# A change to a kernel

A Trainium2 kernel in Tile for eight cores. Each change is traced through the code before it is run; then its result is given, and at the end why.

## The inputs

From the reference program:

~~~python
kernel_name = 'mk_conv_preact_d1_conv_nchw256_e681e6'
_drawn_inputs = setup_float32
def setup_float32(seed: int = 0):
    np.random.seed(seed)
    _w = jnp.asarray
    def _rec_inputs():
        import jax
        import jax.numpy as jnp
        _gk = jax.random.key(0)
        x = 1.508e-05 + 1 * jax.random.normal(jax.random.fold_in(_gk, 1), (4, 256, 256, 256), jnp.float32)
        return x
    x = _rec_inputs()
    def _L0_conv_setup():
        import jax, jax.numpy as jnp
        import numpy as np
        N = 4
        C = 256
        H = 256
        W = 256
        P = 32
        W_GRAD = 0.5
        W_ACT = 0.5
        PROP = 0.5
        def _grad_mag(x):
            n, c, h, w = x.shape
            xf = x.reshape(n * c, 1, h, w)
            gx = jnp.array([[[[-1.0, 0.0, 1.0]]]], dtype=x.dtype)
            gy = jnp.array([[[[-1.0], [0.0], [1.0]]]], dtype=x.dtype)
            dn = ('NCHW', 'OIHW', 'NCHW')
            ex = jax.lax.conv_general_dilated(xf, gx, (1, 1), ((0, 0), (1, 1)), dimension_numbers=dn)
            ey = jax.lax.conv_general_dilated(xf, gy, (1, 1), ((1, 1), (0, 0)), dimension_numbers=dn)
            return (jnp.abs(ex) + jnp.abs(ey)).reshape(n, c, h, w)
        key = jax.random.key(0)
        x = jax.random.normal(key, (N, C, H, W), dtype=jnp.float32)
        return {'x': x}
    _L0_conv_all = _L0_conv_setup()
    _L0_conv_in = {k: v for k, v in _L0_conv_all.items() if k in ()}
    del _L0_conv_all
    return {
        "x": x,
    }
def setup_float32(seed=0):
    import zlib
    import numpy as np
    out = dict(_drawn_inputs(seed))
    spreads = {}
    factors = {}
    for name, (base, spread) in spreads.items():
        noise = np.random.default_rng([zlib.crc32(name.encode()), seed]).standard_normal(out[name].shape)
        drawn = base * np.exp(spread * noise) if base else spread * noise
        out[name] = jnp.asarray(drawn.astype(out[name].dtype))
    for name, factor in factors.items():
        out[name] = (out[name] * factor).astype(out[name].dtype)
    return out
def setup_inputs():
    return {k: jnp.asarray(v).astype(jnp.bfloat16) for k, v in setup_float32(0).items()}
~~~

## The kernel

This version passes the check below.

~~~python
from contextlib import ExitStack
import numpy as np
from concourse import mybir, bass
from concourse.libnrt import get_dma_mask_from_physical, PhysicalAddress, logical_to_physical_core_id
BF = mybir.dt.bfloat16
F32 = mybir.dt.float32
OP = mybir.AluOpType
AF = mybir.ActivationFunctionType
AX = mybir.AxisListType
ET = mybir.EngineType
N, C, H, W = 4, 256, 256, 256
NCORE = 8
SLOTS = 4
NRING = 3
NWARM = 12
NEL = 8 * H * W
TINY = -1e-37
def input_shard_spec():
    return {}
def _consts():
    p = np.arange(128)
    c, hs = p // 16, p % 16
    h2, c2, pr2 = p // 64, (p // 8) % 8, p % 8
    cols = {}
    m64 = np.arange(64)
    pair = ((c[:, None] == m64 // 8) & ((hs // 2)[:, None] == m64 % 8)).astype(np.float32)
    cols["pair"] = pair
    cols["pos"] = 0.5 * pair
    cols["neg"] = -0.5 * pair
    cols["sht"] = ((p[:, None] == p[None, :] - 1) & (hs[None, :] != 0)).astype(np.float32)
    cols["shb"] = ((p[:, None] == p[None, :] + 1) & (hs[None, :] != 15)).astype(np.float32)
    nb1 = sum(v.shape[1] for v in cols.values())
    for h in range(2):
        cols[f"exp{h}"] = (
            (h2[:, None] == h) & (c2[:, None] == c[None, :]) & (pr2[:, None] == (hs // 2)[None, :])
        ).astype(np.float32)
    cols["idx"] = np.broadcast_to(np.arange(256, dtype=np.float32), (128, 256)).copy()
    nb = sum(v.shape[1] for v in cols.values())
    cols["edge"] = np.stack([hs == 0, hs == 15], 1).astype(np.float32)
    cols["dsel"] = ((h2 * 8 + c2)[:, None] == np.arange(16)[None, :]).astype(np.float32)
    cols["prsel"] = (pr2[:, None] == np.arange(8)[None, :]).astype(np.float32)
    cols["rep8"] = ((p[:, None] < 8) & (p[:, None] == pr2[None, :])).astype(np.float32)
    eye = np.eye(128, dtype=np.float32)
    cols["i25"], cols["ihp"], cols["ihn"] = -2.5 * eye, 0.5 * eye, -0.5 * eye
    k8 = np.arange(8)
    cols["cvec"] = np.broadcast_to(1024.0 + 32.0 * ((k8 == 0) | (k8 == 7)), (128, 8)).astype(np.float32)
    off, o = {}, 0
    for k, v in cols.items():
        off[k] = (o, o + v.shape[1])
        o += v.shape[1]
    arr = np.concatenate(list(cols.values()), 1).astype(np.float32)
    cab = np.zeros((8, 128, 2), np.float32)
    for r in range(8):
        for q in range(2):
            cab[r, :, q] = 32 * r + 16 * q + 8 * h2 + c2
    return arr, off, nb1, nb, cab
def kernel(tc, ins, outs):
    nc = tc.nc
    x, out = ins["x"], outs[0]
    groups = [list(range(8))]
    arr, off, nb1, nb, cab = _consts()
    bfa = arr[:, :nb].astype(mybir.dt.np(BF))
    cbt = nc.inline_tensor(np.ascontiguousarray(bfa[:, :nb1]), name="cbt")
    cbt2 = nc.inline_tensor(np.ascontiguousarray(bfa[:, nb1:]), name="cbt2")
    cft = nc.inline_tensor(np.ascontiguousarray(arr[:, nb:]), name="cft")
    cabt = nc.inline_tensor(cab, name="cabt")
    pid = nc.sync.partition_id()
    with ExitStack() as es:
        P = lambda name, bufs: es.enter_context(tc.sbuf_pool(name=name, bufs=bufs))
        PS = lambda name, bufs: es.enter_context(tc.psum_pool(name=name, bufs=bufs))
        cp = P("cp", 1)
        xp = P("xp", 8)
        mp = P("mp", 2)
        rp = P("rp", NRING)
        gp_ = P("gp", 1)
        sp = P("sp", 2)
        kp = P("kp", 2)
        psA, psX, psM, psR = PS("psA", 2), PS("psX", 2), PS("psM", 2), PS("psR", 2)
        es.enter_context(tc.manual_schedule())
        def load(n, s):
            xt = xp.tile([128, 16, W], BF, name="xt")
            nc.sync.dma_start(
                out=xt[:].rearrange("p r w -> p (r w)"),
                in_=x[n, bass.ds(pid * 32 + 8 * s, 8)].rearrange("c (hs r) w -> (c hs) (r w)", r=16),
                cond=None if n < 2 else (pid != 0),
            )
            return xt
        junk = cp.tile([128, 16 * W], BF, name="junk")
        nc.gpsimd.memset(junk[:, 0:512], 1.0)
        inv = cp.tile([128, 128], F32, name="inv")
        nc.gpsimd.memset(inv[:], 1.0 / NEL)
        warm = cp.tile([128, 1], F32, name="warm")
        nc.scalar.activation(warm[:], inv[:, 0:1], AF.Sqrt)
        cb = cp.tile([128, nb1], BF, name="cb")
        nc.scalar.dma_start(out=cb[:], in_=cbt[:, :])
        xts = {0: [load(0, s) for s in range(4)]}
        cf = cp.tile([128, arr.shape[1] - nb], F32, name="cf")
        nc.sync.dma_start(out=cf[:], in_=cft[:, :])
        xts[1] = [load(1, s) for s in range(2)]
        cb2 = cp.tile([128, nb - nb1], BF, name="cb2")
        nc.sync.dma_start(out=cb2[:], in_=cbt2[:, :])
        cabs = cp.tile([128, 2], F32, name="cabs")
        nc.sync.dma_start(out=cabs[:], in_=cabt[bass.ds(pid, 1), :, :].rearrange("a p q -> (a p) q"))
        xts[1] += [load(1, s) for s in range(2, 4)]
        B = lambda k: cb[:, off[k][0]:off[k][1]] if off[k][1] <= nb1 else cb2[:, off[k][0] - nb1:off[k][1] - nb1]
        Fc = lambda k: cf[:, off[k][0] - nb:off[k][1] - nb]
        wps = psR.tile([128, 2, 256], F32, name="R")
        for i in range(NWARM):
            nc.tensor.matmul(wps[0:64], junk[:, 0:64], junk[:, 0:512], start=True, stop=True)
        tie = cp.tile([128, 2, 256], BF, name="tie")
        sums = []
        for q in range(2):
            t = cp.tile([128, 4], F32, name=f"sums{q}")
            nc.gpsimd.memset(t[:], 0.0)
            sums.append(t)
        def mmseq(seq):
            for o, wk, r, st, sp_ in seq:
                nc.tensor.matmul(o, B(wk), r, start=st, stop=sp_, skip_group_check=True)
        def zipped(a, b):
            r = []
            for i in range(max(len(a), len(b))):
                r += a[i:i + 1] + b[i:i + 1]
            mmseq(r)
        def scores(n):
            st = {"sv": []}
            mine = kp.tile([8, 2, 128], F32, name="mine")
            pr = []
            for q in range(2):
                pr.append(dict(
                    acc=psA.tile([128, 2, W], F32, name="acc"), xs=psX.tile([128, 2, W], F32, name="xs"),
                    xsb=kp.tile([128, 2, W], F32, name="xsb"), sums=sums[q]))
            half = lambda s: (64 * (s % 2), 64 * (s % 2) + 64)
            def sq(s):
                nc.scalar.activation(junk[:], xts[n][s][:].rearrange("p r w -> p (r w)"), AF.Square,
                                     accum_out=pr[s // 2]["sums"][:, 2 + s % 2:3 + s % 2])
            def xc(s):
                lo, hi = half(s)
                d = pr[s // 2]
                nc.scalar.activation(d["xsb"][lo:hi], d["xs"][lo:hi], AF.Copy, accum_out=d["sums"][lo:hi, s % 2:s % 2 + 1])
            def xs_mm(s):
                lo, hi = half(s)
                return [(pr[s // 2]["xs"][lo:hi], "pair", xts[n][s][:, 2 * j:2 * j + 2, :], j == 0, j == 7) for j in range(8)]
            def mx(s):
                xt = xts[n][s]
                t = mp.tile([128, 16, W], BF, name="m")
                nc.vector.tensor_tensor(t[:, :, 0:254], xt[:, :, 0:254], xt[:, :, 2:256], OP.max)
                lo, hi = half(s)
                A = pr[s // 2]["acc"][lo:hi]
                return [(A[:, :, 1:255], "pair", t[:, 2 * j:2 * j + 2, 0:254], j == 0, False) for j in range(8)]
            def my(s):
                xt = xts[n][s]
                t = mp.tile([128, 16, W], BF, name="m")
                nc.vector.tensor_tensor(t[:, 1:15, :], xt[:, 0:14, :], xt[:, 2:16, :], OP.max)
                lo, hi = half(s)
                A = pr[s // 2]["acc"][lo:hi]
                return [(A, "pair", t[:, 1 + 2 * j:3 + 2 * j, :], False, False) for j in range(7)]
            def stats_mm(q):
                d = pr[q]
                stp = psM.tile([128, 512], F32, name="psm")
                nc.tensor.matmul(stp[:, 0:4], inv[:], d["sums"][:], start=True, stop=True)
                d["stp"] = stp
            def stats(q):
                d = pr[q]
                mv = kp.tile([128, 4], F32, name="mv")
                nc.vector.tensor_copy(mv[:], d["stp"][:, 0:4])
                em = kp.tile([128, 2, 2], F32, name="em")
                nc.vector.tensor_tensor(em[:], mv[:, 0:2].unsqueeze(2).broadcast_to([128, 2, 2]),
                                        Fc("edge").unsqueeze(1).broadcast_to([128, 2, 2]), OP.mult)
                nv = kp.tile([128, 2], F32, name="nv")
                nc.vector.tensor_tensor(nv[:], mv[:, 0:2], mv[:, 0:2], OP.mult)
                nc.vector.tensor_tensor(nv[:], mv[:, 2:4], nv[:], OP.subtract)
                nc.vector.tensor_scalar(nv[:], nv[:], 0.0, 1e-5, OP.max, OP.add)
                d["mv"], d["em"], d["nv"] = mv, em, nv
            def shift(s):
                shp = psM.tile([128, 512], F32, name="psm")
                xt = xts[n][s]
                nc.tensor.matmul(shp[:, 0:256], B("sht"), xt[:, 15, :], start=True, stop=True)
                nc.tensor.matmul(shp[:, 256:512], B("shb"), xt[:, 0, :], start=True, stop=True)
                return shp
            def halo(s, shp):
                d = pr[s // 2]
                hal = sp.tile([128, 2, W], BF, name="hal")
                for e in range(2):
                    nc.scalar.activation(hal[:, e, :], shp[:, 256 * e:256 * e + 256], AF.Identity,
                                         bias=d["em"][:, s % 2, e:e + 1])
                return hal
            def sqrt(q):
                d = pr[q]
                sd = kp.tile([128, 2], F32, name="sd")
                nc.scalar.activation(sd[:], d["nv"][:], AF.Sqrt)
                d["sd"] = sd
            def ed(s, hal):
                xt = xts[n][s]
                t = sp.tile([128, 2, W], BF, name="ed")
                nc.vector.tensor_tensor(t[:], hal[:], xt[:, 1:15:13, :], OP.max)
                lo, hi = half(s)
                A = pr[s // 2]["acc"][lo:hi]
                return [(A, "pair", t[:], False, False), (A, "pos", xt[:, 0:16:15, :], False, False),
                        (A, "neg", hal[:], False, False)]
            def mm(s):
                xt = xts[n][s]
                t = mp.tile([128, 16, W], BF, name="m")
                nc.vector.tensor_scalar(t[:], xt[:], pr[s // 2]["mv"][:, s % 2:s % 2 + 1], None, OP.max)
                lo, hi = half(s)
                A = pr[s // 2]["acc"][lo:hi]
                return ([(A, "pair", t[:, 2 * j:2 * j + 2, :], False, False) for j in range(8)]
                        + [(A[:, :, 0:256:255], "pair", t[:, 2 * j:2 * j + 2, 1:255:253], False, j == 7) for j in range(8)])
            def patch_sums(q):
                A, xsb = pr[q]["acc"], pr[q]["xsb"]
                blk = lambda t: t[:].rearrange("p a (k w) -> p a k w", k=8)
                for o, wk, r in (
                    (A[:], "i25", xsb[:]),
                    (blk(A)[:, :, :, 0:32:31], "ihp", blk(xsb)[:, :, :, 0:32:31]),
                    (A[:, :, 32:225:32], "ihn", xsb[:, :, 31:224:32]),
                    (A[:, :, 31:224:32], "ihn", xsb[:, :, 32:225:32]),
                ):
                    nc.tensor.matmul(o, Fc(wk), r, start=False, stop=False, skip_group_check=True)
            def pretail(q):
                d = pr[q]
                mv = d["mv"]
                sv = kp.tile([128, 2, 4], F32, name=f"sv{q}")
                m16 = sp.tile([128, 2], BF, name="m16")
                nc.vector.tensor_copy(m16[:], mv[:, 0:2])
                nc.vector.reciprocal(sv[:, :, 0], d["sd"][:])
                nc.vector.scalar_tensor_tensor(sv[:, :, 1], mv[:, 0:2], -1.0, sv[:, :, 0], OP.mult, OP.mult)
                nc.vector.scalar_tensor_tensor(sv[:, :, 2], m16[:], -1.0, sv[:, :, 0], OP.mult, OP.mult)
                nc.vector.tensor_scalar(sv[:, :, 3], sv[:, :, 0], 2.0, None, OP.mult)
                st["sv"].append(sv)
                mP = kp.tile([128, 2], F32, name="mP")
                for h in range(2):
                    nc.vector.tensor_copy(mP[64 * h:64 * h + 64, :], sv[64 * h:64 * h + 64, h, 2:4])
                t1 = kp.tile([128, 8], F32, name="t1")
                nc.vector.tensor_scalar(t1[:], Fc("cvec"), mP[:, 0:1], None, OP.mult)
                d["t1"], d["mP"] = t1, mP
            def tail(q):
                d = pr[q]
                r1 = sp.tile([128, 8], F32, name="r1")
                nc.vector.tensor_reduce(r1[:], d["acc"][:].rearrange("p a (k w) -> p k a w", k=8), AX.XY, OP.add)
                S = kp.tile([128, 8], F32, name=f"S{q}")
                nc.vector.scalar_tensor_tensor(S[:], r1[:], d["mP"][:, 1:2], d["t1"][:], OP.mult, OP.add)
                st[f"S{q}"] = S
                rd = sp.tile([128, 16, 8], F32, name="rd")
                nc.vector.tensor_tensor(
                    rd[:], S[:].unsqueeze(1).broadcast_to([128, 16, 8]),
                    Fc("dsel").unsqueeze(2).broadcast_to([128, 16, 8]), OP.mult)
                gp = psM.tile([128, 512], F32, name="psm")
                nc.tensor.matmul(gp[0:8, 0:128], Fc("prsel"), rd[:].rearrange("p a b -> p (a b)"), start=True, stop=True)
                nc.scalar.copy(mine[:, q, :], gp[0:8, 0:128])
            sq(0)
            mmseq(xs_mm(0))
            xc(0)
            mmseq(mx(0))
            g = my(0)
            sq(1)
            zipped(xs_mm(1), g)
            xc(1)
            stats_mm(0)
            g = mx(1)
            sq_early = n > 0
            if sq_early:
                sq(2)
            zipped(xs_mm(2), g)
            mmseq(my(1))
            stats(0)
            sh0, sh1 = shift(0), shift(1)
            hal0, hal1 = halo(0, sh0), halo(1, sh1)
            sqrt(0)
            if not sq_early:
                sq(2)
            xc(2)
            sq(3)
            zipped(xs_mm(3), mx(2))
            xc(3)
            mmseq(my(2))
            patch_sums(0)
            g = ed(0, hal0)
            mmseq(g + mm(0))
            g = ed(1, hal1)
            mmseq(g + mm(1))
            pretail(0)
            mmseq(mx(3))
            stats_mm(1)
            mmseq(my(3))
            stats(1)
            sh2, sh3 = shift(2), shift(3)
            hal2, hal3 = halo(2, sh2), halo(3, sh3)
            sqrt(1)
            patch_sums(1)
            if n == 0:
                for q in range(2):
                    nc.vector.tensor_scalar(tie[:, q, :], B("idx"), cabs[:, q:q + 1], TINY, OP.is_lt, OP.mult)
            g = ed(2, hal2)
            mmseq(g + mm(2))
            g = ed(3, hal3)
            mmseq(g + mm(3))
            pretail(1)
            tail(0)
            tail(1)
            st["mine"] = mine
            return st
        def exchange(st):
            every = cp.tile([8, NCORE, 256], F32, name=f"every")
            with tc.collective(replica_groups=groups, shared_outs=[every[:]], sems=1) as cc:
                (rs,) = cc.sems
                inc = cc.remote_dma_broadcast_einops(
                    every[:], st["mine"][:].rearrange("p a b -> p (a b)"), remote_sem=rs, repeat="R p f -> S p R f")
                cc.wait_inc(rs, inc, acquire=[every[:]])
            st["every"] = every
        def apply(n, st):
            ev = st["every"][:].rearrange("p r (c k) -> p k (r c)", k=8)
            cnt = kp.tile([128, 2, 8], F32, name="cnt")
            jr = sp.tile([128, 256], BF, name="jr")
            mk = kp.tile([128, 2, 8], BF, name="mk")
            Rs = mp.tile([128, 8, 256], F32, name="m")
            def rank(q, k, src):
                nc.vector.scalar_tensor_tensor(jr[:], src, st[f"S{q}"][:, k:k + 1], tie[:, q, :],
                                               OP.subtract, OP.is_gt, accum_out=cnt[:, q, k:k + 1])
            def coef(q):
                sv = st["sv"][q]
                nc.vector.tensor_scalar(mk[:, q, :], cnt[:, q, :], 127.5, None, OP.is_lt)
                ep = psM.tile([128, 512], F32, name="psm")
                ab = kp.tile([128, 2, 2, 8], F32, name=f"ab{q}")
                for h in range(2):
                    nc.tensor.matmul(ep[:, 8 * h:8 * h + 8], B(f"exp{h}"), mk[:, q, :], start=True, stop=True)
                for h in range(2):
                    e = ep[:, 8 * h:8 * h + 8]
                    nc.vector.tensor_scalar(ab[:, h, 0, :], e, sv[:, h, 0:1], 1.0, OP.mult, OP.add)
                    nc.vector.tensor_scalar(ab[:, h, 1, :], e, sv[:, h, 1:2], None, OP.mult)
                return ab
            def affine(s, ab, act):
                xt, h = xts[n][s], s % 2
                for k in range(8):
                    v = xt[:, :, 32 * k:32 * k + 32]
                    if act:
                        nc.scalar.activation(v, v, AF.Identity, scale=ab[:, h, 0, k:k + 1], bias=ab[:, h, 1, k:k + 1])
                    else:
                        nc.vector.tensor_scalar(v, v, ab[:, h, 0, k:k + 1], ab[:, h, 1, k:k + 1], OP.mult, OP.add)
            for k2 in range(4):
                R = psR.tile([128, 2, 256], F32, name="R")
                nc.tensor.matmul(R[:], Fc("rep8")[0:8, :], ev[:, 2 * k2:2 * k2 + 2, :], start=True, stop=True)
                nc.scalar.copy(Rs[:, 2 * k2:2 * k2 + 2, :], R[:])
                for kk in range(2):
                    rank(0, 2 * k2 + kk, R[:, kk, :])
            ab = coef(0)
            affine(0, ab, False)
            affine(1, ab, True)
            for k in range(8):
                rank(1, k, Rs[:, k, :])
            ab = coef(1)
            affine(2, ab, False)
            affine(3, ab, False)
        def own_store(n, s):
            nc.sync.dma_start(
                out=out[n, 8 * s:8 * s + 8].rearrange("c (hs r) w -> (c hs) (r w)", r=16),
                in_=xts[n][s][:].rearrange("p r w -> p (r w)"), cond=(pid == 0))
        def round_(n, s, hf):
            recv = rp.tile([128, 7, 8 * W], BF, name="recv")
            src = xts[n][s]
            k = 8 * n + 2 * s + hf
            with tc.collective(replica_groups=groups, shared_outs=[recv[:]], sems=2,
                               alternate_barrier_sems=True, stream=f"ring{k % NRING}") as cc:
                rs, ls = cc.sems
                for arm in tc.SwitchCoreId([ET.Pool], n=128):
                    r = arm.logical % 8
                    base = arm.logical - r
                    if r == 0:
                        cc.wait_entry_barrier(synchronizes=[])
                        tot = sum(
                            bin(get_dma_mask_from_physical(logical_to_physical_core_id(base + t), int(arm))).count("1")
                            for t in range(1, 8))
                        cc.wait_inc(rs, tot, acquire=[recv[:]])
                    else:
                        tp = logical_to_physical_core_id(base)
                        pa = PhysicalAddress.from_phys(tp)
                        mask = get_dma_mask_from_physical(int(arm), tp)
                        piece = src[:, 8 * hf:8 * hf + 8, :]
                        cc.remote_dma(
                            recv[:, r - 1, :], piece.rearrange("p r w -> p (r w)"),
                            remote_sem=rs, local_sem=ls, pid=pa.pnc, routing_id=pa.rid, dma_engine_mask=mask)
                        cc.wait_inc(ls, bin(mask).count("1"), acquire_for_writing=[piece],
                                    block_collective=k >= 8 * N - 4)
            ov = out[n].rearrange("(r s c) (hs f rr) w -> r s f (c hs) (rr w)", r=8, s=4, hs=16, f=2)
            nc.sync.dma_start(
                out=ov[1:8, s, hf].rearrange("r p e -> p r e"), in_=recv[:], cond=(pid == 0))
        def stage(n, s):
            stg = gp_.tile([128, 16 * W], BF, name="stg")
            nc.sync.dma_start(out=stg[:], in_=x[n, 8 * s:8 * s + 8].rearrange("c (hs r) w -> (c hs) (r w)", r=16),
                              cond=(pid == 1 + s % 3))
            return stg
        def feed(n, s, stg):
            xt = xts[n][s]
            with tc.collective(replica_groups=groups, shared_outs=[xt[:]], sems=1,
                               alternate_barrier_sems=True, stream="feed") as cc:
                (rs,) = cc.sems
                for arm in tc.SwitchCoreId([ET.Pool], n=128):
                    r = arm.logical % 8
                    base = arm.logical - r
                    f = 1 + s % 3
                    if r == f:
                        tp = logical_to_physical_core_id(base)
                        pa = PhysicalAddress.from_phys(tp)
                        cc.remote_dma(xt[:].rearrange("p r w -> p (r w)"), stg[:], remote_sem=rs,
                                      pid=pa.pnc, routing_id=pa.rid,
                                      dma_engine_mask=get_dma_mask_from_physical(int(arm), tp))
                    else:
                        cc.wait_entry_barrier(synchronizes=[])
                        if r == 0:
                            mask = get_dma_mask_from_physical(logical_to_physical_core_id(base + f), int(arm))
                            cc.wait_inc(rs, bin(mask).count("1"), acquire=[xt[:]])
        sts = {0: scores(0)}
        exchange(sts[0])
        apply(0, sts[0])
        sts[1] = scores(1)
        due = None
        for s in range(SLOTS):
            own_store(0, s)
        for n in range(N):
            for s in range(SLOTS):
                if n:
                    own_store(n, s)
                round_(n, s, 0)
                round_(n, s, 1)
                nxt = None
                if n + 2 < N:
                    xts.setdefault(n + 2, []).append(load(n + 2, s))
                if due:
                    feed(*due)
                    if due[1] == SLOTS - 1:
                        sts[due[0]] = scores(due[0])
                    due = None
                if n + 2 < N:
                    due = (n + 2, s, stage(n + 2, s))
                if s == 2 and n + 1 < N:
                    exchange(sts[n + 1])
                    apply(n + 1, sts[n + 1])
~~~

## The check

Each version is built for the chip and then run in the instruction-level simulator with its race detector on. The run must end, and the outputs must be finite and agree with the reference within bounds. A version can fail by a data race, a semaphore race, a deadlock, NaN or inf, wrong values, a read of memory that it has not written, or a refusal by the build. The simulator fills memory that was never written with NaN and refuses most reads of bytes that still belong to an earlier tile. Tile gives a tile its slot at its first write; tiles of one tag take their slots in the order in which the code first writes them, while other ready work may be reordered; a deadlock over slots is found when the kernel is built.

## Change 1, to the kernel above

~~~diff
--- before.py
+++ after.py
@@ -11,7 +11,8 @@
 N, C, H, W = 4, 256, 256, 256
 NCORE = 8
 SLOTS = 4
-NRING = 3
+NB = 5
+STEPS = 16 * N
 NWARM = 12
 NEL = 8 * H * W
 TINY = -1e-37
@@ -69,16 +70,23 @@
         P = lambda name, bufs: es.enter_context(tc.sbuf_pool(name=name, bufs=bufs))
         PS = lambda name, bufs: es.enter_context(tc.psum_pool(name=name, bufs=bufs))
         cp = P("cp", 1)
-        xp = P("xp", 8)
         mp = P("mp", 2)
-        rp = P("rp", NRING)
         gp_ = P("gp", 1)
         sp = P("sp", 2)
         kp = P("kp", 2)
-        psA, psX, psM, psR = PS("psA", 2), PS("psX", 2), PS("psM", 2), PS("psR", 2)
+        psA, psX, psM = PS("psA", 2), PS("psX", 4), PS("psM", 2)
         es.enter_context(tc.manual_schedule())
+        X = [[cp.tile([128, 16, W], BF, name=f"x{b}{s}") for s in range(SLOTS)] for b in range(2)]
+        recv = [cp.tile([128, 7, 4 * W], BF, name=f"recv{b}") for b in range(NB)]
+        every = [cp.tile([8, NCORE, 256], F32, name=f"every{b}") for b in range(2)]
+        cc = es.enter_context(tc.collective(
+            replica_groups=groups, sems=2 * NB + N + 3 + 1 + SLOTS,
+            shared_outs=[t[:] for t in recv + every + X[0] + X[1]]))
+        slots = list(cc.sems)
+        take = lambda k: [slots.pop(0) for _ in range(k)]
+        data, cred, exs, sent, csent, fed = take(NB), take(NB), take(N), take(3), take(1)[0], take(SLOTS)
         def load(n, s):
-            xt = xp.tile([128, 16, W], BF, name="xt")
+            xt = X[n % 2][s]
             nc.sync.dma_start(
                 out=xt[:].rearrange("p r w -> p (r w)"),
                 in_=x[n, bass.ds(pid * 32 + 8 * s, 8)].rearrange("c (hs r) w -> (c hs) (r w)", r=16),
@@ -104,7 +112,7 @@
         xts[1] += [load(1, s) for s in range(2, 4)]
         B = lambda k: cb[:, off[k][0]:off[k][1]] if off[k][1] <= nb1 else cb2[:, off[k][0] - nb1:off[k][1] - nb1]
         Fc = lambda k: cf[:, off[k][0] - nb:off[k][1] - nb]
-        wps = psR.tile([128, 2, 256], F32, name="R")
+        wps = psX.tile([128, 2, W], F32, name="X")
         for i in range(NWARM):
             nc.tensor.matmul(wps[0:64], junk[:, 0:64], junk[:, 0:512], start=True, stop=True)
         tie = cp.tile([128, 2, 256], BF, name="tie")
@@ -127,7 +135,7 @@
             pr = []
             for q in range(2):
                 pr.append(dict(
-                    acc=psA.tile([128, 2, W], F32, name="acc"), xs=psX.tile([128, 2, W], F32, name="xs"),
+                    acc=psA.tile([128, 2, W], F32, name="acc"), xs=[None, None],
                     xsb=kp.tile([128, 2, W], F32, name="xsb"), sums=sums[q]))
             half = lambda s: (64 * (s % 2), 64 * (s % 2) + 64)
             def sq(s):
@@ -136,10 +144,12 @@
             def xc(s):
                 lo, hi = half(s)
                 d = pr[s // 2]
-                nc.scalar.activation(d["xsb"][lo:hi], d["xs"][lo:hi], AF.Copy, accum_out=d["sums"][lo:hi, s % 2:s % 2 + 1])
+                nc.scalar.activation(d["xsb"][lo:hi], d["xs"][s % 2][lo:hi], AF.Copy, accum_out=d["sums"][lo:hi, s % 2:s % 2 + 1])
             def xs_mm(s):
                 lo, hi = half(s)
-                return [(pr[s // 2]["xs"][lo:hi], "pair", xts[n][s][:, 2 * j:2 * j + 2, :], j == 0, j == 7) for j in range(8)]
+                t = psX.tile([128, 2, W], F32, name="X")
+                pr[s // 2]["xs"][s % 2] = t
+                return [(t[lo:hi], "pair", xts[n][s][:, 2 * j:2 * j + 2, :], j == 0, j == 7) for j in range(8)]
             def mx(s):
                 xt = xts[n][s]
                 t = mp.tile([128, 16, W], BF, name="m")
@@ -254,22 +264,19 @@
             sq(1)
             zipped(xs_mm(1), g)
             xc(1)
-            stats_mm(0)
             g = mx(1)
-            sq_early = n > 0
-            if sq_early:
-                sq(2)
+            sq(2)
             zipped(xs_mm(2), g)
             mmseq(my(1))
+            stats_mm(0)
+            sh0, sh1 = shift(0), shift(1)
+            g = mx(2)
             stats(0)
-            sh0, sh1 = shift(0), shift(1)
             hal0, hal1 = halo(0, sh0), halo(1, sh1)
             sqrt(0)
-            if not sq_early:
-                sq(2)
             xc(2)
             sq(3)
-            zipped(xs_mm(3), mx(2))
+            zipped(xs_mm(3), g)
             xc(3)
             mmseq(my(2))
             patch_sums(0)
@@ -278,13 +285,13 @@
             g = ed(1, hal1)
             mmseq(g + mm(1))
             pretail(0)
+            stats_mm(1)
+            sh2, sh3 = shift(2), shift(3)
             mmseq(mx(3))
-            stats_mm(1)
-            mmseq(my(3))
             stats(1)
-            sh2, sh3 = shift(2), shift(3)
             hal2, hal3 = halo(2, sh2), halo(3, sh3)
             sqrt(1)
+            mmseq(my(3))
             patch_sums(1)
             if n == 0:
                 for q in range(2):
@@ -296,22 +303,23 @@
             pretail(1)
             tail(0)
             tail(1)
+            if n == 0:
+                for i in range(NWARM):
+                    wp = psX.tile([128, 2, W], F32, name="X") if i == 0 else wp
+                    nc.tensor.matmul(wp[0:64], junk[:, 0:64], junk[:, 0:512], start=True, stop=True)
             st["mine"] = mine
             return st
-        def exchange(st):
-            every = cp.tile([8, NCORE, 256], F32, name=f"every")
-            with tc.collective(replica_groups=groups, shared_outs=[every[:]], sems=1) as cc:
-                (rs,) = cc.sems
-                inc = cc.remote_dma_broadcast_einops(
-                    every[:], st["mine"][:].rearrange("p a b -> p (a b)"), remote_sem=rs, repeat="R p f -> S p R f")
-                cc.wait_inc(rs, inc, acquire=[every[:]])
-            st["every"] = every
+        def exchange(n, st):
+            ev = every[n % 2]
+            inc = cc.remote_dma_broadcast_einops(
+                ev[:], st["mine"][:].rearrange("p a b -> p (a b)"), remote_sem=exs[n], repeat="R p f -> S p R f")
+            cc.wait_inc(exs[n], inc, acquire=[ev[:]])
+            st["every"] = ev
         def apply(n, st):
             ev = st["every"][:].rearrange("p r (c k) -> p k (r c)", k=8)
             cnt = kp.tile([128, 2, 8], F32, name="cnt")
             jr = sp.tile([128, 256], BF, name="jr")
             mk = kp.tile([128, 2, 8], BF, name="mk")
-            Rs = mp.tile([128, 8, 256], F32, name="m")
             def rank(q, k, src):
                 nc.vector.scalar_tensor_tensor(jr[:], src, st[f"S{q}"][:, k:k + 1], tie[:, q, :],
                                                OP.subtract, OP.is_gt, accum_out=cnt[:, q, k:k + 1])
@@ -327,109 +335,109 @@
                     nc.vector.tensor_scalar(ab[:, h, 0, :], e, sv[:, h, 0:1], 1.0, OP.mult, OP.add)
                     nc.vector.tensor_scalar(ab[:, h, 1, :], e, sv[:, h, 1:2], None, OP.mult)
                 return ab
-            def affine(s, ab, act):
+            def affine(s, ab, ks, act):
                 xt, h = xts[n][s], s % 2
-                for k in range(8):
+                for k in ks:
                     v = xt[:, :, 32 * k:32 * k + 32]
                     if act:
                         nc.scalar.activation(v, v, AF.Identity, scale=ab[:, h, 0, k:k + 1], bias=ab[:, h, 1, k:k + 1])
                     else:
                         nc.vector.tensor_scalar(v, v, ab[:, h, 0, k:k + 1], ab[:, h, 1, k:k + 1], OP.mult, OP.add)
+            Rt = []
             for k2 in range(4):
-                R = psR.tile([128, 2, 256], F32, name="R")
+                R = psX.tile([128, 2, W], F32, name="X")
                 nc.tensor.matmul(R[:], Fc("rep8")[0:8, :], ev[:, 2 * k2:2 * k2 + 2, :], start=True, stop=True)
-                nc.scalar.copy(Rs[:, 2 * k2:2 * k2 + 2, :], R[:])
-                for kk in range(2):
-                    rank(0, 2 * k2 + kk, R[:, kk, :])
-            ab = coef(0)
-            affine(0, ab, False)
-            affine(1, ab, True)
-            for k in range(8):
-                rank(1, k, Rs[:, k, :])
-            ab = coef(1)
-            affine(2, ab, False)
-            affine(3, ab, False)
+                Rt.append(R)
+            for q in range(2):
+                for k in range(8):
+                    rank(q, k, Rt[k // 2][:, k % 2, :])
+                ab = coef(q)
+                for s, cut in ((2 * q, 6), (2 * q + 1, 3)):
+                    affine(s, ab, range(cut), False)
+                    affine(s, ab, range(cut, 8), True)
         def own_store(n, s):
             nc.sync.dma_start(
                 out=out[n, 8 * s:8 * s + 8].rearrange("c (hs r) w -> (c hs) (r w)", r=16),
                 in_=xts[n][s][:].rearrange("p r w -> p (r w)"), cond=(pid == 0))
-        def round_(n, s, hf):
-            recv = rp.tile([128, 7, 8 * W], BF, name="recv")
-            src = xts[n][s]
-            k = 8 * n + 2 * s + hf
-            with tc.collective(replica_groups=groups, shared_outs=[recv[:]], sems=2,
-                               alternate_barrier_sems=True, stream=f"ring{k % NRING}") as cc:
-                rs, ls = cc.sems
-                for arm in tc.SwitchCoreId([ET.Pool], n=128):
-                    r = arm.logical % 8
-                    base = arm.logical - r
-                    if r == 0:
+        def target(arm, base, to):
+            tp = logical_to_physical_core_id(base + to)
+            pa = PhysicalAddress.from_phys(tp)
+            return dict(pid=pa.pnc, routing_id=pa.rid), get_dma_mask_from_physical(int(arm), tp)
+        bits = lambda m: [i for i in range(16) if m >> i & 1]
+        piece = lambda k: xts[k // 16][k // 4 % 4][:, 4 * (k % 4):4 * (k % 4) + 4, :]
+        def step(k, feed=None):
+            b = k % NB
+            for arm in tc.SwitchCoreId([ET.Pool], n=128):
+                r = arm.logical % 8
+                base = arm.logical - r
+                if r == 0:
+                    if k >= NB:
+                        rel = [recv[b][:]] + ([X[feed[0] % 2][feed[1]][:]] if feed else [])
+                        for t in range(1, 8):
+                            to, mask = target(arm, base, t)
+                            cc.remote_sem_update(cred[b], **to, dma_engine_mask=1 << bits(mask)[t % len(bits(mask))],
+                                                 release=rel, local_sem=csent)
+                    else:
                         cc.wait_entry_barrier(synchronizes=[])
-                        tot = sum(
-                            bin(get_dma_mask_from_physical(logical_to_physical_core_id(base + t), int(arm))).count("1")
-                            for t in range(1, 8))
-                        cc.wait_inc(rs, tot, acquire=[recv[:]])
-                    else:
-                        tp = logical_to_physical_core_id(base)
-                        pa = PhysicalAddress.from_phys(tp)
-                        mask = get_dma_mask_from_physical(int(arm), tp)
-                        piece = src[:, 8 * hf:8 * hf + 8, :]
-                        cc.remote_dma(
-                            recv[:, r - 1, :], piece.rearrange("p r w -> p (r w)"),
-                            remote_sem=rs, local_sem=ls, pid=pa.pnc, routing_id=pa.rid, dma_engine_mask=mask)
-                        cc.wait_inc(ls, bin(mask).count("1"), acquire_for_writing=[piece],
-                                    block_collective=k >= 8 * N - 4)
-            ov = out[n].rearrange("(r s c) (hs f rr) w -> r s f (c hs) (rr w)", r=8, s=4, hs=16, f=2)
+                    tot = sum(len(bits(get_dma_mask_from_physical(logical_to_physical_core_id(base + t), int(arm))))
+                              for t in range(1, 8))
+                    cc.wait_inc(data[b], tot, acquire=[recv[b][:]])
+                    if feed:
+                        mask = get_dma_mask_from_physical(logical_to_physical_core_id(base + 1), int(arm))
+                        cc.wait_inc(fed[feed[1]], len(bits(mask)), acquire=[X[feed[0] % 2][feed[1]][:]])
+                else:
+                    to, mask = target(arm, base, 0)
+                    if k >= 3:
+                        cc.wait_inc(sent[k % 3], len(bits(mask)), block_collective=True)
+                        nc.gpsimd.keepalive_nop([nc.gpsimd.lower_ap(piece(k - 3))])
+                    if k >= NB:
+                        cc.wait_inc(cred[b], 1, block_collective=True)
+                    cc.remote_dma(recv[b][:, r - 1, :], piece(k).rearrange("p r w -> p (r w)"), remote_sem=data[b],
+                                  local_sem=sent[k % 3], dma_engine_mask=mask, **to)
+                    if feed and r == 1:
+                        cc.remote_dma(X[feed[0] % 2][feed[1]][:].rearrange("p r w -> p (r w)"), feed[2][:],
+                                      remote_sem=fed[feed[1]], dma_engine_mask=mask, **to)
+            n, s, qt = k // 16, k // 4 % 4, k % 4
+            ov = out[n].rearrange("(r s c) (hs f rr) w -> r s f (c hs) (rr w)", r=8, s=4, hs=16, f=4)
             nc.sync.dma_start(
-                out=ov[1:8, s, hf].rearrange("r p e -> p r e"), in_=recv[:], cond=(pid == 0))
+                out=ov[1:8, s, qt].rearrange("r p e -> p r e"), in_=recv[b][:], cond=(pid == 0))
         def stage(n, s):
             stg = gp_.tile([128, 16 * W], BF, name="stg")
             nc.sync.dma_start(out=stg[:], in_=x[n, 8 * s:8 * s + 8].rearrange("c (hs r) w -> (c hs) (r w)", r=16),
-                              cond=(pid == 1 + s % 3))
-            return stg
-        def feed(n, s, stg):
-            xt = xts[n][s]
-            with tc.collective(replica_groups=groups, shared_outs=[xt[:]], sems=1,
-                               alternate_barrier_sems=True, stream="feed") as cc:
-                (rs,) = cc.sems
-                for arm in tc.SwitchCoreId([ET.Pool], n=128):
-                    r = arm.logical % 8
-                    base = arm.logical - r
-                    f = 1 + s % 3
-                    if r == f:
-                        tp = logical_to_physical_core_id(base)
-                        pa = PhysicalAddress.from_phys(tp)
-                        cc.remote_dma(xt[:].rearrange("p r w -> p (r w)"), stg[:], remote_sem=rs,
-                                      pid=pa.pnc, routing_id=pa.rid,
-                                      dma_engine_mask=get_dma_mask_from_physical(int(arm), tp))
-                    else:
-                        cc.wait_entry_barrier(synchronizes=[])
-                        if r == 0:
-                            mask = get_dma_mask_from_physical(logical_to_physical_core_id(base + f), int(arm))
-                            cc.wait_inc(rs, bin(mask).count("1"), acquire=[xt[:]])
+                              cond=(pid == 1))
+            return (n, s, stg)
         sts = {0: scores(0)}
-        exchange(sts[0])
+        exchange(0, sts[0])
         apply(0, sts[0])
         sts[1] = scores(1)
-        due = None
         for s in range(SLOTS):
             own_store(0, s)
-        for n in range(N):
-            for s in range(SLOTS):
-                if n:
-                    own_store(n, s)
-                round_(n, s, 0)
-                round_(n, s, 1)
-                nxt = None
-                if n + 2 < N:
-                    xts.setdefault(n + 2, []).append(load(n + 2, s))
-                if due:
-                    feed(*due)
-                    if due[1] == SLOTS - 1:
-                        sts[due[0]] = scores(due[0])
-                    due = None
-                if n + 2 < N:
-                    due = (n + 2, s, stage(n + 2, s))
-                if s == 2 and n + 1 < N:
-                    exchange(sts[n + 1])
-                    apply(n + 1, sts[n + 1])
+        staged = stage(2, 0)
+        for k in range(STEPS):
+            n, s, qt = k // 16, k // 4 % 4, k % 4
+            if n and qt == 0:
+                own_store(n, s)
+            j = (k - 8) // 4
+            feed = None
+            if k >= 8 and qt == 0 and j < 8:
+                feed = staged
+            step(k, feed)
+            if feed:
+                staged = stage(2 + (j + 1) // 4, (j + 1) % 4) if j < 7 else None
+                if j % 4 == 3:
+                    sts[2 + j // 4] = scores(2 + j // 4)
+            i = (k - 6) // 4
+            if k >= 6 and qt == 2 and i < 8:
+                xts.setdefault(2 + i // 4, []).append(load(2 + i // 4, i % 4))
+            if k % 16 == 10 and n + 1 < N:
+                exchange(n + 1, sts[n + 1])
+                apply(n + 1, sts[n + 1])
+        for arm in tc.SwitchCoreId([ET.Pool], n=128):
+            r = arm.logical % 8
+            base = arm.logical - r
+            if r == 0:
+                cc.wait_inc(csent, 7 * (STEPS - NB), block_collective=True)
+            else:
+                mask = target(arm, base, 0)[1]
+                for k in range(STEPS - 3, STEPS):
+                    cc.wait_inc(sent[k % 3], len(bits(mask)), block_collective=True)
~~~

### Trace

1. Hunks in order.
 - Constants: `NRING` goes; `NB = 5` and `STEPS = 64` come.
 - Pools: `xp`, `rp` and `psR` go, and `psX` grows to 4. Fixed `X` (8 tiles), `recv` (5) and `every` (2) come, with one collective holding all semaphores.
 - `load` writes `X[n % 2][s]`.
 - The warmup tile and each `xs_mm` take tag `X`.
 - `scores`: `stats_mm`, `shift`, `mx` and `my` are moved; `sq(2)` is always early; a second warmup runs at n == 0.
 - `exchange` uses `every[n % 2]` and `exs[n]`.
 - `apply`: `Rs` goes, four R tiles stay in PSUM, and affine work is split by k.
 - `round_` and `feed` become `step`, with credits; only core 1 stages.
 - The main loop is rewritten and a drain is added.

2. Space. PSUM is psA 2 + psX 4 + psM 2 = 8 banks, exactly the eight of a partition. In SBUF, `X` is 8 x 8192, as `xp` was. `recv` was 3 x 28672 = 86016 and is 5 x 14336 = 71680. `every` grows by 8192. The net change is -6144 bytes. It fits.

3. Semaphore count: 2*5+4+3+1+4 = 22; the takes are 5+5+4+3+1+4 = 22. None is missing.

4. Tag `X`. The order is warmup b0, xs0 b1, xs1 b2, xs2 b3, xs3 b0, wp b1, then R0 b2, R1 b3, R2 b0, R3 b1. The earlier users (`xc` reads) precede. All four R stay live through both rank loops and exactly four slots exist. The next `scores` writes xs0 after the ranks of R0. No cycle arises.

5. Tag `psm`: `stats_mm(0)`, `shift(0)`, `shift(1)` make three tiles for two slots, and the stats read comes later in the text. Can this deadlock? `shift(1)` waits for the stp slot, freed by `tensor_copy(mv[:], d["stp"][:, 0:4])` on DVE. Before it DVE has only `mx(2)`, whose `m` slot is that of `mx(1)`, freed by `zipped(xs_mm(2), g)`, earlier on PE. DVE reaches the copy without `shift(1)`, and other ready work may proceed.
 For pair 1, `shift(3)` waits for the stats(1) copy. DVE runs `mx(3)` first, taking the `m` slot of `mm(0)` (order mx2, my2, mm0, mm1, mx3), whose matmuls precede. This also clears, provided the scheduler does not demand strict text order across engines.

6. Accumulation in `acc`. Per half, `mx` still starts the group (j == 0), followed by `my`, patch and the rest with no start. `patch_sums(1)` runs after `mmseq(my(3))`, so both halves are seeded. By the Trainium skill's PSUM page, a start clears only the written quadrants of a bank. Halves at 0 and 64 do not disturb one another. The separate xs banks are read only at `[lo:hi]`, which was written.

7. The second warmup reads `junk[:, 0:512]`, by then squares written by `sq`; its result is never read. No unwritten bytes are involved.

8. `apply`: the DVE columns range(6) or range(3) and the ACT columns are disjoint and cover 0..7. `rank` on q = 1 has one PSUM tensor input (R), with `tie` in SBUF and an SBUF scalar. That is legal, and the values equal the old fp32 copy.

9. Receive buffers. At k = 0..4 the buffers are fresh. At k = 5, b = 0: core 0 issues `remote_sem_update(cred[0], release=[recv[0]])`, so the store of step 0 must have ended. Senders execute `cc.wait_inc(cred[b], 1)` before `remote_dma`. The middle trip k = 32, b = 2 releases the store of step 27; the last, k = 63, b = 3, that of step 58.
 Could data of step k+5 satisfy the wait of step k? The credit for k+5 follows core 0's `cc.wait_inc(data[b], tot)` for k on the same queue. No mixing.

10. Reuse of `X` on senders. `load(2, 0)` comes after step 6. Step 6 waits `sent[0]` for step 3 and then does `keepalive_nop` on piece(3), the last quarter of slot 0. Earlier pieces 0..2 were waited at steps 3..5. `load(3, 0)` comes at k = 22, after piece(19). Each `sent` semaphore has one transfer outstanding, since step k waits for k-3 first.

11. `X` on core 0. Feed j = 0 at k = 8 writes `X[0][0]`. Core 1 sends it after its `cred[3]` wait, and that credit's release list includes `X[0][0]`, covering `own_store(0, 0)`. For j = 4 at k = 24, `own_store(1, 0)` was at k = 16. The second use of `fed[s]` follows its first wait through a credit. `scores(2)` at k = 20 follows feed j = 3 and load i = 3 at k = 18.

12. `every` reuse: could exchange 2 overwrite `every[0]` on a core still reading it? A sender reaches exchange 2 only after `scores(2)`, which follows `apply(1)` on PE, which needed every peer's `mine` of 1. A peer's `mine` 1 came from `scores(1)`, whose PE work follows the R matmuls of `apply(0)`; matmuls complete in order by the Trainium skill's TensorE page. The same chain holds for exchange 3.

13. `stg` has one slot, and now core 1 refills it every time. The feed's `remote_dma` names no `local_sem`. What keeps `stage(2, 1)` off bytes still being sent? No printed wait does it. The previous code also sent `stg[:]` without `local_sem`, and there `stage(3, 0)` followed `feed(2, 3)`, both on core 1, though a collective's end stood between. Whether Tile tracks the local completion itself when no `local_sem` is given is not shown. Tile is described as supplying all semaphores, and `stg` is an ordinary tile; `mine` depends on the same thing. No failure can be derived.

14. Waiting cycles. At step k core 0 sends credits first, then waits for data; a sender waits `sent`, credit, then sends. Image 1's first send at k = 16 needs exchange 1, at k = 10, which all cores reach. Image 2's at k = 32 needs `scores(2)` at k = 20 and exchange at k = 26. Image 3's at k = 48 needs `scores(3)` at k = 36 and exchange at k = 42. No cycle appears.

15. Drain: csent gets 7 increments at each of 59 steps, and the wait is 7*(64-5). `sent` is waited for steps 61..63. The totals balance. Output indexing: f = 4, rr = 4 rows, matching `piece`'s four rows and `recv`'s 1024 elements.

16. Weighing: ring, credits, feeds and exchanges each have a line that orders them. The riskiest new access is the refill of `stg` on core 1, resting on Tile's own tracking of the send; next is the psM order, closed by the stats copy not needing the blocked shift. The forecast is a pass, with a data race at `stg` as the main alternative.

Verdict before the run: it passes the check (chance of passing: 69 in 100).

### Result

The version failed with a semaphore race.

~~~text
concourse.bass_interp.WorkerRaceCondition: Worker process crashed during simulation: 1 (exit code 1)
Worker 1 raised bass_rust.SemaphoreRace: core 1 (I-13638) increments semaphore 119:collective_18_88 from 16 to 32 and is ordered neither after PE (I-72535)'s wait for it >= 16 nor after core 1 (I-3853) (incremented it to 16), which that wait counted: on hardware it may land first and be what that wait saw instead.
~~~

## Trying a fix

Core 1's increment I-13638 takes semaphore 119 from 16 to 32; PE (I-72535) waited for >= 16, which core 1's I-3853 had supplied. The takes put `fed[0]` at index 18, and only `exs` and `fed` guard operands of PE; each `exs` is used once, so this is likely `fed[0]`, fed at k = 8 for `X[0][0]` and at k = 24 for `X[1][0]`. Step 11 says a credit orders the reuse. But the `wait_inc` on `fed` blocks nothing: the wait sits on the readers in `scores(2)`. The credit at k = 24 releases `recv[4]` and `X[1][0]`, never `X[0][0]`, and `exchange(2)` comes at k = 26. Feeds at k = 28, 32, 36 follow that exchange on Pool. The change brought in the shared `fed` slots. A semaphore per feed removes all four reuses, without making credits wait for `scores(2)`.

~~~diff
--- before.py
+++ after.py
@@ -81,9 +81,9 @@
         every = [cp.tile([8, NCORE, 256], F32, name=f"every{b}") for b in range(2)]
         cc = es.enter_context(tc.collective(
-            replica_groups=groups, sems=2 * NB + N + 3 + 1 + SLOTS,
+            replica_groups=groups, sems=2 * NB + N + 3 + 1 + 2 * SLOTS,
             shared_outs=[t[:] for t in recv + every + X[0] + X[1]]))
         slots = list(cc.sems)
         take = lambda k: [slots.pop(0) for _ in range(k)]
-        data, cred, exs, sent, csent, fed = take(NB), take(NB), take(N), take(3), take(1)[0], take(SLOTS)
+        data, cred, exs, sent, csent, fed = take(NB), take(NB), take(N), take(3), take(1)[0], take(2 * SLOTS)
         def load(n, s):
             xt = X[n % 2][s]
@@ -385,5 +385,5 @@
                     if feed:
                         mask = get_dma_mask_from_physical(logical_to_physical_core_id(base + 1), int(arm))
-                        cc.wait_inc(fed[feed[1]], len(bits(mask)), acquire=[X[feed[0] % 2][feed[1]][:]])
+                        cc.wait_inc(fed[SLOTS * (feed[0] - 2) + feed[1]], len(bits(mask)), acquire=[X[feed[0] % 2][feed[1]][:]])
                 else:
                     to, mask = target(arm, base, 0)
@@ -397,5 +397,5 @@
                     if feed and r == 1:
                         cc.remote_dma(X[feed[0] % 2][feed[1]][:].rearrange("p r w -> p (r w)"), feed[2][:],
-                                      remote_sem=fed[feed[1]], dma_engine_mask=mask, **to)
+                                      remote_sem=fed[SLOTS * (feed[0] - 2) + feed[1]], dma_engine_mask=mask, **to)
             n, s, qt = k // 16, k // 4 % 4, k % 4
             ov = out[n].rearrange("(r s c) (hs f rr) w -> r s f (c hs) (rr w)", r=8, s=4, hs=16, f=4)
~~~

Images 2 and 3 give indices 0 to 3 and 4 to 7, so every feed counts on a semaphore used once and no later increment can stand in for an earlier one. The collective takes 26 semaphores instead of 22; a limit on that number is the new risk. Buffers and order are unchanged. A later fault, most likely at the refill of `stg` or in the last steps, may have been hidden by the early stop. Chance of passing: 77 in 100.

The patched version passed the check.

The patch changes only the `fed` slots, so the pass bears out that the reported semaphore was one of them; no chip ran this version. It cures the reuse and keeps every send, credit and overlap of the change, at the price of four more slots. The pass does not show what protects `stg`.

## Why change 1 failed

The rule, which the message also words, is that an increment that a wait did not count must be ordered after the wait or after the increments that it counted. In the failing version a sender's own credit wait gives neither order unless core 0's credit itself follows the waiting reader or the counted increments.

Before the change each feed had a collective of its own, with `alternate_barrier_sems=True` and, on the receiving core, `cc.wait_entry_barrier(synchronizes=[])`. The single collective has one set of slots for all feeds and leaves their reuse to the credits.

By the Trainium skill's DMA page, a semaphore increment lands after every earlier write from its SDMA engine. Core 1's step-9 data uses the same mask behind the k = 8 feed, and core 0's credits from k = 14 on, that of k = 24 included, depend on it. On a chip (not run) the first feed should thus have landed, if that rule holds for these remote DMAs. The checker counts no such order for these remote DMAs.

The trace in hindsight. Step 11 went wrong: "The second use of `fed[s]` follows its first wait through a credit." It tested the bytes of `X` against the release list, then assumed that the list also covered the semaphore's waiter. Writing the index of `X` beside that of `fed[feed[1]]` for each feed would have shown one slot for two buffers.

Steps 9 and 14 treat `cc.wait_inc(data[b], tot, ...)` as holding core 0's Pool queue. By default it holds nothing there; for `data` the order comes from `release=rel` on `recv[b]`, whose store waited for the count. Step 9's conclusion survives.

Step 13's doubt over `stg` stands unchanged in the patched version, which passed. Step 3 counted the slots without asking how often each is reused. Step 16 repeats the error of step 11 when it says that the feeds each have a line that orders them: no line orders the feed at k = 24 after the wait for the feed at k = 8.

To carry over. When per-transfer collectives become one collective with reused semaphore slots, check for each reuse that the second send is ordered after an access that waited for the first count, or after the increments counted there. A credit that releases the buffer which the first `wait_inc` acquired is one way, and a later exchange that depends on its reader is another. The `wait_inc` line itself is not enough, because by default it blocks nothing: the wait sits on what comes later, such as that core's accesses to that buffer.
